# Cross-attention layer followed by a top-4 mixture-of-experts feed-forward layer

A Trainium2 kernel in raw Bass, and a series of changes to it. Each change is traced through the code, then its result is given.

The kernel handles 16 groups of 512 tokens, and each `step` walks 32 slots in which `experts` works on group `g`, `back` on `g + 1` and `front` on `g + 2`. `front` turns and projects the inputs and SP places the q, k and v rows; `back` does scores, softmax, attention output, the second normalisation and the routing; `experts` does the up and down products of 8 experts in 4 chunks each. PE does all matrix products, ScalarE the activations and most PSUM copies, VectorE most elementwise work, and GpSimd the powers, some low-part subtractions and the running sum `acc`. For the projections, the router and the experts, operands are split into a high and a low float32r part and multiplied in three passes. Each engine has its own queue, and only counting semaphores order work between queues, mostly with waits whose counts grow with the group index.

## The inputs

The reference program's inputs, by name, type and shape:

~~~text
x: float32 [128, 64, 128]
ctx_1024: float32 [128, 64, 128]
L0_xattn_Wq: float32 [128, 128]
L0_xattn_Wk: float32 [128, 128]
L0_xattn_Wv: float32 [128, 128]
L0_ffn_router_w: float32 [128, 8]
L0_ffn_up_w: float32 [8, 128, 512]
L0_ffn_down_w: float32 [8, 512, 128]
~~~

## The kernel

This version passes the check below.

~~~python
from contextlib import ExitStack
import concourse.bass as bass
from concourse import mybir
F32 = mybir.dt.float32
F32R = mybir.dt.float32r
ALU = mybir.AluOpType
ACT = mybir.ActivationFunctionType
AX = mybir.AxisListType
P = 128
HEADS = 16
TOPK = 4
EPS = 1e-5
E_BASE = 2.718281828459045
def build(nc, x, ctx_in, wq, wk, wv, router_w, up_w, down_w, out):
    NSEQ, SEQ, D = x.shape
    _, _, HID = up_w.shape
    E = router_w.shape[1]
    DH = D // HEADS
    NORM = float(DH) ** -0.5
    PAIR = 2 * SEQ
    TOK = 512
    PAIRS = TOK // PAIR
    G = NSEQ * SEQ // TOK
    S = 2
    J = HEADS // S
    PARTS = 4
    T = HEADS // 2
    CH = HID // P
    U = E * CH
    HALF = PAIRS * SEQ
    LAG = 3
    TURN_C, NORM1, V_OUT, TURN_X, K_OUT, Q_OUT, V_MOVE = 1, 2, 3, 8, 10, 14, 18
    SCORE_EVERY = 3
    EXP = SCORE_EVERY * PAIRS
    NORM2, TURN_X2, ROUTE = 18, 21, 23
    POWERS = (25, 26, 27, 29)
    W_TURN, OUT = 2, 6
    NH = 4
    POOL_LOW = [slot for slot in range(U) if (slot % 2 and slot not in POWERS) or slot in (6, 10)]
    DVE_LOW = [slot for slot in range(U) if slot not in POOL_LOW]
    assert PAIR == P and D == P and S * 2 * PARTS * DH == P and G % 2 == 0
    x_v = x.rearrange("(g r b) s d -> g (b s) r d", r=PAIRS, b=2)
    c_v = ctx_in.rearrange("(g r b) s d -> g (b s) r d", r=PAIRS, b=2)
    o_v = out.rearrange("(g r b) s d -> g (b s) r d", r=PAIRS, b=2)
    with ExitStack() as stack:
        def sb(name, shape, dt=F32):
            return stack.enter_context(nc.sbuf_tensor(name, shape, dt))
        def ps(name, shape):
            return stack.enter_context(nc.psum_tensor(name, shape, F32))
        def sem(name):
            return stack.enter_context(nc.semaphore(name))
        up_hi = sb("up_hi", [P, E, HID], F32R)
        up_lo = sb("up_lo", [P, E, HID], F32R)
        dn_hi = sb("dn_hi", [P, E, CH, D], F32R)
        dn_lo = sb("dn_lo", [P, E, CH, D], F32R)
        w_hi = sb("w_hi", [P, 3, D], F32R)
        w_lo = sb("w_lo", [P, 3, D], F32R)
        r_raw = sb("r_raw", [P, E])
        r_hi = sb("r_hi", [P, E], F32R)
        r_lo = sb("r_lo", [P, E], F32R)
        ident = sb("ident", [P, P])
        pick = sb("pick", [P, E, P], F32R)
        earlier = sb("earlier", [P, E, E])
        minus_half = sb("minus_half", [P, PAIRS])
        e_base = sb("e_base", [P, E])
        x_in = sb("x_in", [P, 2, PAIRS, D])
        c_in = sb("c_in", [P, PAIRS, D])
        stats = sb("stats", [P, PAIRS, 6])
        mean_var = sb("mean_var", [P, PAIRS, 2])
        var_eps = sb("var_eps", [P, PAIRS])
        rstd = sb("rstd", [P, PAIRS])
        xn = sb("xn", [P, PAIRS, D])
        cT_hi = sb("cT_hi", [P, TOK], F32R)
        cT_lo = sb("cT_lo", [P, TOK], F32R)
        xT_hi = sb("xT_hi", [P, TOK], F32R)
        xT_lo = sb("xT_lo", [P, TOK], F32R)
        q_hi = sb("q_hi", [P, 2, SEQ, PAIRS], F32R)
        q_lo = sb("q_lo", [P, 2, SEQ, PAIRS], F32R)
        k_hi = sb("k_hi", [P, 2, PAIRS, SEQ], F32R)
        k_lo = sb("k_lo", [P, 2, PAIRS, SEQ], F32R)
        v_sb = sb("v_sb", [P, PAIRS, 2, DH * T])
        q_rows = sb("q_rows", [P, J, 2 * SEQ, PAIRS], F32R)
        k_rows = sb("k_rows", [P, J, S, PAIRS, SEQ], F32R)
        v_rows = sb("v_rows", [P, PAIRS, 2, 2, (DH + 1) * T])
        row_max = sb("row_max", [P, HEADS])
        probs = sb("probs", [P, PAIRS, HEADS, SEQ])
        probsT = sb("probsT", [P, T, P])
        inv_sum = sb("inv_sum", [P, HEADS])
        att = sb("att", [P, HEADS, DH])
        x1 = sb("x1", [P, 2, PAIRS, D])
        x2_hi = sb("x2_hi", [P, 2, TOK], F32R)
        x2_lo = sb("x2_lo", [P, 2, TOK], F32R)
        wT = sb("wT", [P, TOK], F32R)
        logit_max = sb("logit_max", [P, PAIRS])
        logits = sb("logits", [P, PAIRS, E])
        expert_p = sb("expert_p", [P, PAIRS, E])
        above = sb("above", [P, PAIRS, E, E])
        same = sb("same", [P, PAIRS, E, E])
        rank = sb("rank", [P, PAIRS, E])
        w_sel = sb("w_sel", [P, PAIRS, E])
        w_sum = sb("w_sum", [P, PAIRS])
        w_inv = sb("w_inv", [P, PAIRS])
        w_norm = sb("w_norm", [P, PAIRS, E])
        w_round = sb("w_round", [P, PAIRS, E], F32R)
        w_split = sb("w_split", [P, PAIRS, 2, E])
        h_full = sb("h_full", [P, NH, TOK])
        w_raw = h_full[:].rearrange("p a m -> p (a m)")[:, 0:3 * D].rearrange("p (i d) -> p i d", i=3)
        h_hi = sb("h_hi", [P, NH, TOK], F32R)
        h_lo = sb("h_lo", [P, NH, TOK], F32R)
        wb = sb("wb", [P, TOK])
        prod = sb("prod", [P, 2, TOK])
        acc = sb("acc", [P, TOK])
        o_sb = sb("o_sb", [P, PAIRS, D])
        p_s = ps("p_s", [P, 2, 512])
        p_t = ps("p_t", [P, 512])
        p_m = ps("p_m", [P, 512])
        p_u = ps("p_u", [P, 2, 512])
        p_y = ps("p_y", [P, 2, 512])
        up_loaded = sem("up_loaded")
        dn_loaded = sem("dn_loaded")
        w_loaded = sem("w_loaded")
        x_loaded = sem("x_loaded")
        c_loaded = sem("c_loaded")
        q_placed = sem("q_placed")
        k_placed = sem("k_placed")
        v_placed = sem("v_placed")
        stored = sem("stored")
        pool_const = sem("pool_const")
        zeroed = sem("zeroed")
        w_turned = sem("w_turned")
        const_step = sem("const_step")
        w_step = sem("w_step")
        up_split = sem("up_split")
        dn_split = sem("dn_split")
        w_split_done = sem("w_split_done")
        pick_ready = sem("pick_ready")
        var_ready = [sem(f"var_ready_{k}") for k in (1, 2)]
        rstd_ready = [sem(f"rstd_ready_{k}") for k in (1, 2)]
        ln_step = [sem(f"ln_step_{k}") for k in (1, 2)]
        xn_ready = [sem(f"xn_ready_{k}") for k in (1, 2)]
        c_turned = sem("c_turned")
        x_turned = sem("x_turned")
        cT_hi_ready = sem("cT_hi_ready")
        cT_lo_ready = sem("cT_lo_ready")
        xT_hi_ready = sem("xT_hi_ready")
        xT_lo_ready = sem("xT_lo_ready")
        k_made = sem("k_made")
        v_made = sem("v_made")
        q_made = sem("q_made")
        k_hi_ready = sem("k_hi_ready")
        k_lo_ready = sem("k_lo_ready")
        v_ready = sem("v_ready")
        q_hi_ready = sem("q_hi_ready")
        q_lo_ready = sem("q_lo_ready")
        scores_ready = sem("scores_ready")
        max_ready = sem("max_ready")
        shifted = sem("shifted")
        exp_done = sem("exp_done")
        turned = sem("turned")
        pT_ready = sem("pT_ready")
        av_done = sem("av_done")
        sums_ready = sem("sums_ready")
        o_read = sem("o_read")
        x1_ready = sem("x1_ready")
        x2_turned = sem("x2_turned")
        x2_hi_ready = sem("x2_hi_ready")
        x2_lo_ready = sem("x2_lo_ready")
        logits_ready = sem("logits_ready")
        route_step = sem("route_step")
        logits_read = sem("logits_read")
        powers = sem("powers")
        ties_marked = sem("ties_marked")
        rank_in = sem("rank_in")
        weights_ready = sem("weights_ready")
        wT_turned = sem("wT_turned")
        round_done = sem("round_done")
        compared = sem("compared")
        wT_ready = sem("wT_ready")
        wb_made = sem("wb_made")
        wb_ready = sem("wb_ready")
        up_done = sem("up_done")
        h_full_ready = sem("h_full_ready")
        h_hi_ready = sem("h_hi_ready")
        h_hi_dve = sem("h_hi_dve")
        h_lo_ready = sem("h_lo_ready")
        h_lo_pool = sem("h_lo_pool")
        down_done = sem("down_done")
        prod_ready = sem("prod_ready")
        acc_ready = sem("acc_ready")
        out_turned = sem("out_turned")
        out_ready = sem("out_ready")
        block = stack.enter_context(nc.Block())
        def f32(ap):
            return ap.bitcast(F32)
        def raw_weights():
            return probs[:].rearrange("p r h k -> p (r h k)")
        def by_group(eng, front, back, experts, drain):
            def step(g, odd, with_experts, with_back, with_front):
                for slot in range(U):
                    if with_experts:
                        experts(g, odd, slot)
                    if with_back:
                        back(g + 1, 1 - odd, slot, with_front)
                    if with_front:
                        front(g + 2, odd, slot)
            step(-2, 0, False, False, True)
            step(-1, 1, False, True, True)
            step(0, 0, True, True, True)
            with eng.Fori(0, (G - 4) // 2) as i:
                step(2 * i + 1, 1, True, True, True)
                step(2 * i + 2, 0, True, True, True)
            step(G - 3, 1, True, True, True)
            step(G - 2, 0, True, True, False)
            step(G - 1, 1, True, False, False)
            drain(G)
        def low_done(eng, g, slot):
            if slot < 0:
                g, slot = g - 1, slot + U
            if slot in POOL_LOW:
                eng.wait_ge(h_lo_pool, len(POOL_LOW) * g + POOL_LOW.index(slot) + 1)
            else:
                eng.wait_ge(h_lo_ready, len(DVE_LOW) * g + DVE_LOW.index(slot) + 1)
        def begun(g, n=1):
            return not isinstance(g, int) or g >= n
        @block.sync
        def _(sp):
            for i, w in enumerate((wk, wv, wq)):
                sp.dma_start(w_raw[:, i, :], w).then_inc(w_loaded, 16)
            sp.dma_start(r_raw[:], router_w).then_inc(w_loaded, 16)
            def spread(rows_of, placed):
                for s in range(S):
                    for b in range(2):
                        for part in range(PARTS):
                            row = 2 * PARTS * DH * s + PARTS * DH * b + DH * part
                            to, src = rows_of(s, b, part, slice(row, row + DH))
                            sp.dma_start(f32(to), f32(src[64 * s:64 * s + 64, b, :, :])).then_inc(placed, 16)
            def load_x_c(g, odd):
                if begun(g):
                    sp.wait_ge(c_turned, g)
                sp.dma_start(c_in[:], c_v[g]).then_inc(c_loaded, 16)
                if begun(g, 2):
                    sp.wait_ge(x1_ready, PAIRS * (g - 1))
                sp.dma_start(x_in[:, odd], x_v[g]).then_inc(x_loaded, 16)
            def front(g, odd, slot):
                if slot == 0 and not begun(g):
                    load_x_c(0, 0)
                    sp.wait_ge(pick_ready, 1)
                    sp.dma_start(raw_weights().rearrange("p (e h) -> p e h", e=E),
                                 up_w.rearrange("e d h -> d e h")).then_inc(up_loaded, 16)
                if slot == K_OUT + 1:
                    if not begun(g):
                        sp.wait_ge(zeroed, 4)
                    sp.wait_ge(k_hi_ready, g + 1)
                    sp.wait_ge(k_lo_ready, g + 1)
                    spread(lambda s, b, part, rows: (k_rows[rows, :, s, :, :], (k_hi, k_lo)[part % 2]), k_placed)
                if slot == Q_OUT + 1:
                    sp.wait_ge(q_hi_ready, g + 1)
                    sp.wait_ge(q_lo_ready, g + 1)
                    spread(lambda s, b, part, rows: (q_rows[rows, :, SEQ * b:SEQ * b + SEQ, :], (q_hi, q_lo)[part // 2]), q_placed)
                if slot == V_MOVE:
                    if begun(g):
                        sp.wait_ge(av_done, PAIRS * g)
                    for hp in range(2):
                        for b in range(2):
                            sp.dma_start(v_rows[64 * hp:64 * hp + 64, :, b, hp, 0:DH * T],
                                         v_sb[64 * b:64 * b + 64, :, hp, :]).then_inc(v_placed, 16)
                    if not (isinstance(g, int) and g == G - 1):
                        load_x_c(g + 1, 1 - odd)
                    if not begun(g):
                        sp.wait_ge(up_split, 2)
                        sp.dma_start(raw_weights().rearrange("p (e c d) -> p e c d", e=E, c=CH),
                                     down_w.rearrange("e (c p) d -> p e c d", p=P)).then_inc(dn_loaded, 16)
            def back(g, odd, slot, beside):
                pass
            def store(g):
                sp.wait_ge(out_ready, g + 1)
                sp.dma_start(o_v[g], o_sb[:]).then_inc(stored, 16)
            def experts(g, odd, slot):
                if slot == OUT + 1 and begun(g):
                    store(g - 1)
            def drain(g):
                store(g - 1)
                sp.wait_ge(stored, 16 * G)
            by_group(sp, front, back, experts, drain)
        @block.gpsimd
        def _(pool):
            sel = probs[:, 0, :, :].rearrange("p h k -> p (h k)").rearrange("p (e m) -> p e m", e=E)
            nc.gpsimd.memset(ident[:], 0.0).then_inc(pool_const, 1)
            nc.gpsimd.memset(earlier[:], 1.0).then_inc(pool_const, 1)
            nc.gpsimd.memset(sel, 0.0).then_inc(pool_const, 1)
            nc.gpsimd.memset(minus_half[:], -0.5)
            nc.gpsimd.memset(e_base[:], E_BASE).then_inc(pool_const, 1)
            pool.wait_ge(pool_const, 4)
            nc.gpsimd.affine_select(out=ident[:], in_=ident[:], compare_op=ALU.not_equal, fill=1.0, base=0,
                                    pattern=[[-1, P]], channel_multiplier=1).then_inc(pool_const, 1)
            nc.gpsimd.affine_select(out=earlier[:], in_=earlier[:], compare_op=ALU.is_gt, fill=0.0, base=0,
                                    pattern=[[1, E], [-1, E]], channel_multiplier=0).then_inc(pool_const, 1)
            nc.gpsimd.affine_select(out=sel, in_=sel, compare_op=ALU.not_equal, fill=1.0, base=0,
                                    pattern=[[-1, E], [0, P]], channel_multiplier=1).then_inc(pool_const, 1)
            pool.wait_ge(pool_const, 7)
            nc.gpsimd.affine_select(out=sel, in_=sel, compare_op=ALU.not_equal, fill=1.0, base=-E,
                                    pattern=[[-1, E], [0, P]], channel_multiplier=1).then_inc(pool_const, 1)
            def inv_root(g, k):
                pool.wait_ge(var_ready[k], g + 1)
                nc.gpsimd.tensor_tensor(rstd[:], var_eps[:], minus_half[:], ALU.pow).then_inc(rstd_ready[k], 1)
            def front(g, odd, slot):
                if slot == NORM1:
                    inv_root(g, 0)
            def back(g, odd, slot, beside):
                if slot == NORM2:
                    inv_root(g, 1)
                if slot in POWERS:
                    r = POWERS.index(slot)
                    pool.wait_ge(logits_read, g + 1)
                    nc.gpsimd.tensor_tensor(expert_p[:, r, :], e_base[:], logits[:, r, :], ALU.pow).then_inc(powers, 1)
                if slot == ROUTE + 3:
                    pool.wait_ge(compared, g + 1)
                    nc.gpsimd.tensor_tensor(same[:], same[:], earlier[:].unsqueeze(1).broadcast_to([P, PAIRS, E, E]),
                                            ALU.mult).then_inc(ties_marked, 1)
                    pool.wait_ge(ties_marked, g + 1)
                    nc.gpsimd.tensor_tensor(above[:], above[:], same[:], ALU.add).then_inc(rank_in, 1)
            def add(g, odd, e):
                pool.wait_ge(prod_ready, E * g + e + 1)
                if e >= 2:
                    pool.wait_ge(acc_ready, (E - 1) * g + e - 1)
                nc.gpsimd.tensor_tensor(acc[:], acc[:], prod[:, e % 2, :], ALU.add).then_inc(acc_ready, 1)
            def experts(g, odd, slot):
                if slot in (0, CH) and begun(g):
                    add(g - 1, 1 - odd, E - 2 + slot // CH)
                if slot % CH == 0 and slot // CH >= 3:
                    add(g, odd, slot // CH - 2)
                if slot in POOL_LOW:
                    if slot % 2:
                        pool.wait_ge(h_hi_dve, U // 2 * g + slot // 2 + 1)
                    else:
                        pool.wait_ge(h_hi_ready, U // 2 * g + slot // 2 + 1)
                    nc.gpsimd.tensor_tensor(h_lo[:, slot % NH, :], h_full[:, slot % NH, :], f32(h_hi[:, slot % NH, :]),
                                            ALU.subtract).then_inc(h_lo_pool, 1)
            def drain(g):
                add(g - 1, 1, E - 2)
                add(g - 1, 1, E - 1)
            by_group(pool, front, back, experts, drain)
        @block.scalar
        def _(act):
            def front(g, odd, slot):
                if slot == TURN_C:
                    act.wait_ge(c_turned, g + 1)
                    nc.scalar.copy(cT_hi[:], p_t[:]).then_inc(cT_hi_ready, 1)
                if slot == TURN_X:
                    act.wait_ge(x_turned, g + 1)
                    nc.scalar.copy(xT_hi[:], p_t[:]).then_inc(xT_hi_ready, 1)
                if slot == V_OUT:
                    if begun(g):
                        act.wait_ge(v_placed, 16 * 4 * g)
                    act.wait_ge(v_made, g + 1)
                    nc.scalar.activation(v_sb[:].rearrange("p r h c -> p (r h c)"), p_m[:], ACT.Relu).then_inc(v_ready, 1)
                if slot == K_OUT:
                    if begun(g):
                        act.wait_ge(k_placed, 16 * 2 * S * PARTS * g)
                    act.wait_ge(k_made, g + 1)
                    nc.scalar.activation(k_hi[:], p_t[:].rearrange("p (r b k) -> p b r k", b=2, k=SEQ),
                                         ACT.Relu).then_inc(k_hi_ready, 1)
                if slot == Q_OUT:
                    if begun(g):
                        act.wait_ge(q_placed, 16 * 2 * S * PARTS * g)
                    act.wait_ge(q_made, g + 1)
                    nc.scalar.activation(q_hi[:], p_t[:].rearrange("p (r b k) -> p b k r", b=2, k=SEQ),
                                         ACT.Relu).then_inc(q_hi_ready, 1)
            def back(g, odd, slot, beside):
                if slot == EXP:
                    for r in range(PAIRS):
                        act.wait_ge(shifted, PAIRS * g + r + 1)
                        nc.scalar.activation(probs[:, r, :, :], probs[:, r, :, :], ACT.Exp, scale=NORM).then_inc(exp_done, 1)
                if EXP + 3 <= slot < EXP + 1 + PAIRS:
                    r = slot - EXP - 1
                    act.wait_ge(turned, PAIRS * g + r + 1)
                    act.wait_ge(av_done, PAIRS * g + r)
                    nc.scalar.copy(probsT[:].rearrange("p t m -> p (t m)"),
                                   p_s[:].rearrange("p s m -> p (s m)")).then_inc(pT_ready, 1)
                if slot == TURN_X2:
                    act.wait_ge(x2_turned, g + 1)
                    nc.scalar.copy(x2_hi[:, odd, :], p_t[:]).then_inc(x2_hi_ready, 1)
            def spread_weight(g, e):
                act.wait_ge(wb_made, E * g + e + 1)
                if e or begun(g):
                    act.wait_ge(prod_ready, E * g + e)
                nc.scalar.copy(wb[:], p_y[:, (e + 1) % 2, :]).then_inc(wb_ready, 1)
            def experts(g, odd, slot):
                if slot % CH == 1:
                    if slot > CH:
                        spread_weight(g, slot // CH - 1)
                    elif begun(g):
                        spread_weight(g - 1, E - 1)
                if slot == W_TURN + 1:
                    act.wait_ge(wT_turned, g + 1)
                    nc.scalar.copy(wT[0:2 * E, :], p_m[0:2 * E, :]).then_inc(wT_ready, 1)
                act.wait_ge(up_done, U * g + slot + 1)
                if slot >= NH or begun(g):
                    low_done(act, g, slot - NH)
                nc.scalar.activation(h_full[:, slot % NH, :], p_u[:, slot % 2, :], ACT.Gelu_apprx_tanh).then_inc(h_full_ready, 1)
                if slot % 2 == 0:
                    if slot >= NH or begun(g):
                        act.wait_ge(down_done, U * g + slot - NH + 1)
                    nc.scalar.activation(h_hi[:, slot % NH, :], p_u[:, slot % 2, :], ACT.Gelu_apprx_tanh).then_inc(h_hi_ready, 1)
            def drain(g):
                spread_weight(g - 1, E - 1)
            by_group(act, front, back, experts, drain)
        @block.vector
        def _(dve):
            nc.vector.memset(f32(q_rows[:]), 0.0).then_inc(zeroed, 1)
            nc.vector.memset(v_rows[:], 0.0).then_inc(zeroed, 1)
            nc.vector.memset(f32(wT[:]), 0.0).then_inc(zeroed, 1)
            nc.vector.memset(f32(k_rows[:]), 0.0).then_inc(zeroed, 1)
            dve.wait_ge(zeroed, 4)
            for hp in range(2):
                for r in range(PAIRS):
                    nc.vector.memset(v_rows[64 * hp:64 * hp + 64, r, :, hp, DH * T:], 1.0).then_inc(const_step, 1)
            dve.wait_ge(pool_const, 8)
            nc.vector.tensor_copy(pick[:].rearrange("p e m -> p (e m)"),
                                  probs[:, 0, :, :].rearrange("p h k -> p (h k)")).then_inc(pick_ready, 1)
            dve.wait_ge(w_turned, 1)
            for i in range(3):
                w = p_m[:, i * D:(i + 1) * D]
                w = w.rearrange("p (t h d) -> p h d t", h=2, d=DH) if i == 1 else w.rearrange("p (j s d) -> p s d j", s=S, d=DH)
                to = lambda t: t[:, i, :].rearrange("p (a b c) -> p a b c", a=2, b=DH)
                nc.vector.tensor_copy(to(w_hi), w).then_inc(w_step, 1)
                dve.wait_ge(w_step, i + 1)
                nc.vector.tensor_tensor(to(w_lo), w, f32(to(w_hi)), ALU.subtract).then_inc(w_split_done, 1)
            nc.vector.tensor_copy(r_hi[:], r_raw[:]).then_inc(w_step, 1)
            dve.wait_ge(w_step, 4)
            nc.vector.tensor_tensor(r_lo[:], r_raw[:], f32(r_hi[:]), ALU.subtract).then_inc(w_split_done, 1)
            def split_weights():
                raw = raw_weights()
                for loaded, hi, lo, done in ((up_loaded, up_hi[:].rearrange("p e h -> p (e h)"), up_lo[:].rearrange("p e h -> p (e h)"), up_split),
                                             (dn_loaded, dn_hi[:].rearrange("p e c d -> p (e c d)"), dn_lo[:].rearrange("p e c d -> p (e c d)"), dn_split)):
                    dve.wait_ge(loaded, 16)
                    nc.vector.tensor_copy(hi, raw).then_inc(done, 1)
                    dve.wait_ge(done, 1)
                    nc.vector.tensor_tensor(lo, raw, f32(hi), ALU.subtract).then_inc(done, 1)
                dve.wait_ge(dn_split, 2)
            def moments(g, k, src):
                for r in range(PAIRS):
                    i = nc.vector.bn_stats(stats[:, r, :], src[:, r, :])
                i.then_inc(ln_step[k], 1)
                dve.wait_ge(ln_step[k], 2 * g + 1)
                nc.vector.memset(var_eps[:], 0.0)
                for r in range(PAIRS):
                    i = nc.vector.bn_aggr(mean_var[:, r, :], stats[:, r, :])
                i.then_inc(ln_step[k], 1)
                dve.wait_ge(ln_step[k], 2 * g + 2)
                nc.vector.tensor_scalar(var_eps[:], mean_var[:, :, 1], EPS, None, ALU.add).then_inc(var_ready[k], 1)
            def normalise(g, k, src):
                dve.wait_ge(rstd_ready[k], g + 1)
                for r in range(PAIRS):
                    i = nc.vector.tensor_scalar(xn[:, r, :], src[:, r, :], mean_var[:, r, 0:1], rstd[:, r:r + 1],
                                                ALU.subtract, ALU.mult)
                i.then_inc(xn_ready[k], 1)
            def front(g, odd, slot):
                if slot == NORM1:
                    dve.wait_ge(x_loaded, 16 * (g + 1))
                    moments(g, 0, x_in[:, odd])
                if slot == NORM1 + 3:
                    if begun(g, 2):
                        dve.wait_ge(x2_turned, g - 1)
                    normalise(g, 0, x_in[:, odd])
                if slot == TURN_C:
                    dve.wait_ge(cT_hi_ready, g + 1)
                    nc.vector.tensor_tensor(cT_lo[:], p_t[:], f32(cT_hi[:]), ALU.subtract).then_inc(cT_lo_ready, 1)
                if slot == TURN_X:
                    dve.wait_ge(xT_hi_ready, g + 1)
                    nc.vector.tensor_tensor(xT_lo[:], p_t[:], f32(xT_hi[:]), ALU.subtract).then_inc(xT_lo_ready, 1)
                if slot == K_OUT:
                    dve.wait_ge(k_hi_ready, g + 1)
                    for b in range(2):
                        i = nc.vector.scalar_tensor_tensor(
                            out=k_lo[:, b, :, :], in0=p_t[:].rearrange("p (r b k) -> p b r k", b=2, k=SEQ)[:, b, :, :],
                            scalar=0.0, in1=f32(k_hi[:, b, :, :]), op0=ALU.max, op1=ALU.subtract)
                    i.then_inc(k_lo_ready, 1)
                if slot == Q_OUT:
                    dve.wait_ge(q_hi_ready, g + 1)
                    nc.vector.scalar_tensor_tensor(
                        out=q_lo[:].rearrange("p b k r -> p (b k) r"), in0=p_t[:].rearrange("p (r m) -> p m r", r=PAIRS),
                        scalar=0.0, in1=f32(q_hi[:]).rearrange("p b k r -> p (b k) r"), op0=ALU.max,
                        op1=ALU.subtract).then_inc(q_lo_ready, 1)
                if slot == U - 1 and not begun(g):
                    split_weights()
            def back(g, odd, slot, beside):
                if slot < EXP and slot % SCORE_EVERY < 2:
                    r = slot // SCORE_EVERY
                    sc = p_s[:].rearrange("p s (j k) -> p (s j) k", k=SEQ)
                    if slot % SCORE_EVERY == 0:
                        dve.wait_ge(scores_ready, PAIRS * g + r + 1)
                        nc.vector.tensor_reduce(row_max[:], sc, AX.X, ALU.max).then_inc(max_ready, 1)
                    else:
                        dve.wait_ge(max_ready, PAIRS * g + r + 1)
                        nc.vector.tensor_tensor(probs[:, r, :, :], sc, row_max[:].unsqueeze(2).broadcast_to([P, HEADS, SEQ]),
                                                ALU.subtract).then_inc(shifted, 1)
                if slot == EXP:
                    for r in range(2):
                        dve.wait_ge(turned, PAIRS * g + r + 1)
                        if r or begun(g):
                            dve.wait_ge(av_done, PAIRS * g + r)
                        nc.vector.tensor_copy(probsT[:].rearrange("p t m -> p (t m)"),
                                              p_s[:].rearrange("p s m -> p (s m)")).then_inc(pT_ready, 1)
                if slot == EXP or EXP + 2 < slot < EXP + 2 + PAIRS:
                    r = max(slot - EXP - 2, 0)
                    dve.wait_ge(av_done, PAIRS * g + r + 1)
                    o = p_m[:, 0:T * 4 * (DH + 1)].rearrange("p (t b h d) -> p b t h d", t=T, b=2, h=2)
                    inv = inv_sum[:].rearrange("p (t h) -> p t h", h=2)
                    for b in range(2):
                        rows = slice(64 * b, 64 * b + 64)
                        i = nc.vector.reciprocal(inv[rows], o[rows, b, :, :, DH])
                    i.then_inc(sums_ready, 1)
                    dve.wait_ge(sums_ready, PAIRS * g + r + 1)
                    for b in range(2):
                        rows = slice(64 * b, 64 * b + 64)
                        i = nc.vector.tensor_tensor(att[rows].rearrange("p (t h) d -> p t h d", h=2), o[rows, b, :, :, 0:DH],
                                                    inv[rows].unsqueeze(3).broadcast_to([64, T, 2, DH]), ALU.mult)
                    i.then_inc(o_read, 1)
                    dve.wait_ge(o_read, PAIRS * g + r + 1)
                    nc.vector.tensor_tensor(x1[:, odd, r, :], x_in[:, odd, r, :], att[:].rearrange("p h d -> p (h d)"),
                                            ALU.add).then_inc(x1_ready, 1)
                if slot == NORM2:
                    dve.wait_ge(x1_ready, PAIRS * (g + 1))
                    moments(g, 1, x1[:, odd])
                if slot == NORM2 + 1:
                    dve.wait_ge(x_turned, g + 1 + beside)
                    normalise(g, 1, x1[:, odd])
                if slot == TURN_X2:
                    dve.wait_ge(x2_hi_ready, g + 1)
                    nc.vector.tensor_tensor(x2_lo[:, odd, :], p_t[:], f32(x2_hi[:, odd, :]), ALU.subtract).then_inc(x2_lo_ready, 1)
                if slot == ROUTE + 1:
                    dve.wait_ge(logits_ready, g + 1)
                    lg = p_m[:, 0:PAIRS * E].rearrange("p (r e) -> p r e", e=E)
                    nc.vector.tensor_reduce(logit_max[:], lg, AX.X, ALU.max).then_inc(route_step, 1)
                    dve.wait_ge(route_step, 6 * g + 1)
                    nc.vector.tensor_tensor(logits[:], lg, logit_max[:].unsqueeze(2).broadcast_to([P, PAIRS, E]),
                                            ALU.subtract).then_inc(logits_read, 1)
                if slot == ROUTE + 2:
                    dve.wait_ge(logits_read, g + 1)
                    other = logits[:].unsqueeze(2).broadcast_to([P, PAIRS, E, E])
                    own = logits[:].unsqueeze(3).broadcast_to([P, PAIRS, E, E])
                    nc.vector.tensor_tensor(above[:], other, own, ALU.is_gt)
                    nc.vector.tensor_tensor(same[:], other, own, ALU.is_equal).then_inc(compared, 1)
                if slot == ROUTE + 5:
                    dve.wait_ge(rank_in, g + 1)
                    nc.vector.tensor_reduce(rank[:], above[:], AX.X, ALU.add).then_inc(route_step, 1)
                if slot == ROUTE + 7:
                    dve.wait_ge(powers, PAIRS * (g + 1))
                    dve.wait_ge(route_step, 6 * g + 2)
                    nc.vector.scalar_tensor_tensor(out=w_sel[:].rearrange("p r e -> p (r e)"), in0=rank[:].rearrange("p r e -> p (r e)"),
                                                   scalar=TOPK - 0.5, in1=expert_p[:].rearrange("p r e -> p (r e)"),
                                                   op0=ALU.is_lt, op1=ALU.mult).then_inc(route_step, 1)
                    dve.wait_ge(route_step, 6 * g + 3)
                    nc.vector.tensor_reduce(w_sum[:], w_sel[:], AX.X, ALU.add).then_inc(route_step, 1)
                if slot == ROUTE + 8:
                    dve.wait_ge(route_step, 6 * g + 4)
                    nc.vector.reciprocal(w_inv[:], w_sum[:]).then_inc(route_step, 1)
                    dve.wait_ge(route_step, 6 * g + 5)
                    nc.vector.tensor_tensor(w_norm[:], w_sel[:], w_inv[:].unsqueeze(2).broadcast_to([P, PAIRS, E]),
                                            ALU.mult).then_inc(route_step, 1)
                    dve.wait_ge(route_step, 6 * g + 6)
                    nc.vector.tensor_copy(w_round[:], w_norm[:]).then_inc(round_done, 1)
                    dve.wait_ge(round_done, g + 1)
                    nc.vector.tensor_copy(w_split[:, :, 0, :], f32(w_round[:]))
                    nc.vector.tensor_tensor(w_split[:, :, 1, :], w_norm[:], f32(w_round[:]), ALU.subtract).then_inc(weights_ready, 1)
            def weigh(g, odd, e):
                dve.wait_ge(down_done, U * g + CH * (e + 1))
                dve.wait_ge(wb_ready, E * g + e + 1)
                if e >= 3:
                    dve.wait_ge(acc_ready, (E - 1) * g + e - 2)
                elif e in (1, 2) and begun(g):
                    dve.wait_ge(acc_ready, (E - 1) * g)
                to = acc[:] if e == 0 else prod[:, e % 2, :]
                nc.vector.tensor_tensor(to, p_y[:, e % 2, :], wb[:], ALU.mult).then_inc(prod_ready, 1)
            def residual(g, odd):
                dve.wait_ge(out_turned, g + 1)
                if begun(g):
                    dve.wait_ge(stored, 16 * g)
                nc.vector.tensor_tensor(o_sb[:].rearrange("p r d -> p (r d)"), p_t[:],
                                        x1[:, odd].rearrange("p r d -> p (r d)"), ALU.add).then_inc(out_ready, 1)
            def experts(g, odd, slot):
                first = not begun(g)
                if slot % CH == 3:
                    if slot > CH:
                        weigh(g, odd, slot // CH - 1)
                    elif not first:
                        weigh(g - 1, 1 - odd, E - 1)
                dve.wait_ge(h_full_ready, U * g + slot + 1)
                if slot % 2:
                    if slot >= NH or not first:
                        dve.wait_ge(down_done, U * g + slot - NH + 1)
                    nc.vector.tensor_copy(h_hi[:, slot % NH, :], h_full[:, slot % NH, :]).then_inc(h_hi_dve, 1)
                if slot in DVE_LOW:
                    if slot % 2:
                        dve.wait_ge(h_hi_dve, U // 2 * g + slot // 2 + 1)
                    else:
                        dve.wait_ge(h_hi_ready, U // 2 * g + slot // 2 + 1)
                    nc.vector.tensor_tensor(h_lo[:, slot % NH, :], h_full[:, slot % NH, :], f32(h_hi[:, slot % NH, :]),
                                            ALU.subtract).then_inc(h_lo_ready, 1)
                if slot == OUT and not first:
                    residual(g - 1, 1 - odd)
            def drain(g):
                weigh(g - 1, 1, E - 1)
                residual(g - 1, 1)
            by_group(dve, front, back, experts, drain)
        @block.tensor
        def _(pe):
            pe.wait_ge(w_loaded, 64)
            pe.wait_ge(pool_const, 5)
            for i in range(3):
                mm = nc.tensor.transpose(p_m[:, i * D:(i + 1) * D], w_raw[:, i, :], ident[:])
            mm.then_inc(w_turned, 1)
            pe.wait_ge(w_split_done, 4)
            def three(out, lhs_hi, lhs_lo, rhs_hi, rhs_lo, start=True, stop=True):
                nc.tensor.matmul(out, lhs_hi, rhs_hi, start=start, stop=False)
                nc.tensor.matmul(out, lhs_hi, rhs_lo, start=False, stop=False)
                return nc.tensor.matmul(out, lhs_lo, rhs_hi, start=False, stop=stop)
            def turn(bank, src):
                for r in range(4):
                    mm = nc.tensor.transpose(bank[:, r * P:(r + 1) * P], src[:, r, :], ident[:])
                return mm
            def front(g, odd, slot):
                if slot == TURN_C:
                    pe.wait_ge(c_loaded, 16 * (g + 1))
                    if begun(g, 2):
                        pe.wait_ge(x2_hi_ready, g - 1)
                        pe.wait_ge(x2_lo_ready, g - 1)
                    turn(p_t, c_in).then_inc(c_turned, 1)
                if slot == TURN_X:
                    pe.wait_ge(xn_ready[0], g + 1)
                    if begun(g, 3):
                        pe.wait_ge(out_ready, g - 2)
                    turn(p_t, xn).then_inc(x_turned, 1)
                if slot == V_OUT:
                    pe.wait_ge(cT_hi_ready, g + 1)
                    pe.wait_ge(cT_lo_ready, g + 1)
                    if begun(g, 2):
                        pe.wait_ge(wT_ready, g - 1)
                    for r in range(PAIRS):
                        tok = slice(r * P, (r + 1) * P)
                        mm = three(p_m[:, tok], cT_hi[:, tok], cT_lo[:, tok], w_hi[:, 1, :], w_lo[:, 1, :])
                    mm.then_inc(v_made, 1)
                if slot == K_OUT:
                    pe.wait_ge(xT_hi_ready, g + 1)
                    pe.wait_ge(xT_lo_ready, g + 1)
                    three(p_t[:], w_hi[:, 0, :], w_lo[:, 0, :], cT_hi[:], cT_lo[:]).then_inc(k_made, 1)
                if slot == Q_OUT:
                    pe.wait_ge(k_hi_ready, g + 1)
                    pe.wait_ge(k_lo_ready, g + 1)
                    three(p_t[:], w_hi[:, 2, :], w_lo[:, 2, :], xT_hi[:], xT_lo[:]).then_inc(q_made, 1)
            def back(g, odd, slot, beside):
                if slot < EXP and slot % SCORE_EVERY == 0:
                    r = slot // SCORE_EVERY
                    if r == 0:
                        if begun(g):
                            pe.wait_ge(pT_ready, PAIRS * g)
                        pe.wait_ge(k_placed, 16 * 2 * S * PARTS * (g + 1))
                        pe.wait_ge(q_placed, 16 * 2 * S * PARTS * (g + 1))
                    else:
                        pe.wait_ge(shifted, PAIRS * g + r)
                    for j in range(J):
                        mm = nc.tensor.matmul(p_s[:, j // 4, j % 4 * S * SEQ:(j % 4 + 1) * S * SEQ], q_rows[:, j, :, r],
                                              k_rows[:, j, :, r, :], start=True, stop=True)
                    mm.then_inc(scores_ready, 1)
                if EXP + 2 <= slot < EXP + 2 + PAIRS:
                    r = slot - EXP - 2
                    pe.wait_ge(pT_ready, PAIRS * g + r + 1)
                    if r == 0:
                        pe.wait_ge(v_placed, 16 * 4 * (g + 1))
                        if beside:
                            pe.wait_ge(v_ready, g + 2)
                    else:
                        pe.wait_ge(o_read, PAIRS * g + r)
                    vr = v_rows[:, r, :, :, :].rearrange("p b h (d t) -> p (b h) d t", t=T)
                    w = 4 * (DH + 1)
                    for t in range(T):
                        mm = nc.tensor.matmul(p_m[:, t * w:(t + 1) * w], probsT[:, t, :], vr[:, :, :, t], start=True, stop=True)
                    mm.then_inc(av_done, 1)
                if EXP + 1 <= slot < EXP + 1 + PAIRS:
                    r = slot - EXP - 1
                    if r == 0:
                        pe.wait_ge(shifted, PAIRS * (g + 1))
                    pe.wait_ge(exp_done, PAIRS * g + r + 1)
                    for t in range(T):
                        mm = nc.tensor.transpose(p_s[:, t // 4, t % 4 * P:(t % 4 + 1) * P],
                                                 probs[:, r, 2 * t:2 * t + 2, :].rearrange("p h k -> p (h k)"), ident[:])
                    mm.then_inc(turned, 1)
                if slot == TURN_X2:
                    pe.wait_ge(xn_ready[1], g + 1)
                    if beside:
                        pe.wait_ge(q_hi_ready, g + 2)
                        pe.wait_ge(q_lo_ready, g + 2)
                    turn(p_t, xn).then_inc(x2_turned, 1)
                if slot == ROUTE:
                    pe.wait_ge(x2_hi_ready, g + 1)
                    pe.wait_ge(x2_lo_ready, g + 1)
                    pe.wait_ge(o_read, PAIRS * (g + 1))
                    for r in range(PAIRS):
                        tok = slice(r * P, (r + 1) * P)
                        mm = three(p_m[:, r * E:(r + 1) * E], x2_hi[:, odd, tok], x2_lo[:, odd, tok], r_hi[:], r_lo[:])
                    mm.then_inc(logits_ready, 1)
            def down(g, unit):
                e, c = unit // CH, unit % CH
                if unit % 2:
                    pe.wait_ge(h_hi_dve, U // 2 * g + unit // 2 + 1)
                else:
                    pe.wait_ge(h_hi_ready, U // 2 * g + unit // 2 + 1)
                low_done(pe, g, unit)
                if c == 0 and (e or begun(g)):
                    pe.wait_ge(wb_ready, E * g + e)
                three(p_y[:, e % 2, :], dn_hi[:, e, c, :], dn_lo[:, e, c, :], h_hi[:, unit % NH, :], h_lo[:, unit % NH, :],
                      start=(c == 0), stop=(c == CH - 1)).then_inc(down_done, 1)
            def turn_out(g, odd):
                pe.wait_ge(acc_ready, (E - 1) * (g + 1))
                turn(p_t, acc[:].rearrange("p (r m) -> p r m", r=PAIRS)).then_inc(out_turned, 1)
            def spread_weight(g, odd, e):
                if e == 0:
                    pe.wait_ge(wT_ready, g + 1)
                if e or begun(g):
                    pe.wait_ge(prod_ready, E * g + e)
                nc.tensor.matmul(p_y[:, (e + 1) % 2, :], pick[:, e, :], wT[:], start=True, stop=True).then_inc(wb_made, 1)
            def experts(g, odd, slot):
                first = not begun(g)
                e, c = slot // CH, slot % CH
                if slot == 0:
                    pe.wait_ge(x2_lo_ready, g + 1)
                    pe.wait_ge(x2_hi_ready, g + 1)
                    if first:
                        pe.wait_ge(dn_split, 2)
                if slot >= 2 or not first:
                    if slot % 2:
                        pe.wait_ge(h_full_ready, U * g + slot - 1)
                    else:
                        pe.wait_ge(h_hi_ready, U // 2 * g + slot // 2)
                hid = slice(c * P, (c + 1) * P)
                three(p_u[:, slot % 2, :], up_hi[:, e, hid], up_lo[:, e, hid], x2_hi[:, odd, :], x2_lo[:, odd, :]).then_inc(up_done, 1)
                if slot >= LAG:
                    down(g, slot - LAG)
                elif not first:
                    down(g - 1, U + slot - LAG)
                if c == 0:
                    if e:
                        spread_weight(g, odd, e - 1)
                    elif not first:
                        spread_weight(g - 1, 1 - odd, E - 1)
                if slot == W_TURN:
                    pe.wait_ge(weights_ready, g + 1)
                    for r in range(PAIRS):
                        mm = nc.tensor.transpose(p_m[0:2 * E, r * P:(r + 1) * P],
                                                 w_split[:, r, :, :].rearrange("p a e -> p (a e)"), ident[:])
                    mm.then_inc(wT_turned, 1)
                if slot == OUT and not first:
                    turn_out(g - 1, 1 - odd)
            def drain(g):
                down(g - 1, U - LAG)
                spread_weight(g - 1, 1, E - 1)
                for unit in range(U - LAG + 1, U):
                    down(g - 1, unit)
                turn_out(g - 1, 1)
            by_group(pe, front, back, experts, drain)
_INS = ['x', 'ctx_1024', 'L0_xattn_Wq', 'L0_xattn_Wk', 'L0_xattn_Wv', 'L0_ffn_router_w', 'L0_ffn_up_w', 'L0_ffn_down_w']
_OUTS = [((128, 64, 128), 'float32')]
def kernel(**inputs):
    import numpy as _np
    import concourse.bacc as _bacc
    from concourse import mybir as _mybir
    from concourse.bass_utils import run_bass_kernel_spmd as _run
    nc = _bacc.Bacc("TRN2", target_bir_lowering=False, num_devices=1)
    arrays, args = {}, []
    for name in _INS:
        a = _np.ascontiguousarray(inputs[name])
        arrays[f"in_{name}_dram"] = a
        args.append(nc.dram_tensor(f"in_{name}_dram", a.shape, _mybir.dt.from_np(a.dtype), kind="ExternalInput").ap())
    for i, (shape, dtype) in enumerate(_OUTS):
        dt = _mybir.dt.from_np(_np.dtype(dtype))
        args.append(nc.dram_tensor(f"out_{i}_dram", shape, dt, kind="ExternalOutput").ap())
    build(nc, *args)
    r = _run(nc, [arrays], core_ids=[0])
    return r.results[0]["out_0_dram"]
~~~

## The check

Each version is built for the chip and then run in the instruction-level simulator with its race detector on. The run must end, and the outputs must be finite and agree with the reference within bounds. A version can fail by a data race (a PSUM bank conflict among them), a semaphore race, a deadlock, NaN or inf, wrong values, a read of memory that it has not written, or a refusal by the build. The simulator fills memory that was never written with NaN and refuses most reads of bytes that still belong to an earlier tile.

## Change 1, to the kernel above

~~~diff
--- before.py
+++ after.py
@@ -628,13 +628,11 @@
                         pe.wait_ge(x2_lo_ready, g - 1)
                     turn(p_t, c_in).then_inc(c_turned, 1)
                 if slot == TURN_X:
+                    pe.wait_ge(cT_hi_ready, g + 1)
+                    pe.wait_ge(cT_lo_ready, g + 1)
                     pe.wait_ge(xn_ready[0], g + 1)
-                    if begun(g, 3):
-                        pe.wait_ge(out_ready, g - 2)
                     turn(p_t, xn).then_inc(x_turned, 1)
                 if slot == V_OUT:
-                    pe.wait_ge(cT_hi_ready, g + 1)
-                    pe.wait_ge(cT_lo_ready, g + 1)
                     if begun(g, 2):
                         pe.wait_ge(wT_ready, g - 1)
                     for r in range(PAIRS):
@@ -644,6 +642,8 @@
                 if slot == K_OUT:
                     pe.wait_ge(xT_hi_ready, g + 1)
                     pe.wait_ge(xT_lo_ready, g + 1)
+                    if begun(g, 3):
+                        pe.wait_ge(out_ready, g - 2)
                     three(p_t[:], w_hi[:, 0, :], w_lo[:, 0, :], cT_hi[:], cT_lo[:]).then_inc(k_made, 1)
                 if slot == Q_OUT:
                     pe.wait_ge(k_hi_ready, g + 1)
@@ -663,8 +663,8 @@
                         mm = nc.tensor.matmul(p_s[:, j // 4, j % 4 * S * SEQ:(j % 4 + 1) * S * SEQ], q_rows[:, j, :, r],
                                               k_rows[:, j, :, r, :], start=True, stop=True)
                     mm.then_inc(scores_ready, 1)
-                if EXP + 2 <= slot < EXP + 2 + PAIRS:
-                    r = slot - EXP - 2
+                if EXP + 1 <= slot < EXP + 1 + PAIRS:
+                    r = slot - EXP - 1
                     pe.wait_ge(pT_ready, PAIRS * g + r + 1)
                     if r == 0:
                         pe.wait_ge(v_placed, 16 * 4 * (g + 1))
~~~

On the PE queue, the waits on `cT_hi_ready` and `cT_lo_ready` move from `V_OUT` to `TURN_X`, the `out_ready` wait moves to `K_OUT`, and the `av_done` matmuls come one slot earlier. Two things are to be checked: whether the `V_OUT` matmuls read `cT_hi` and `cT_lo` only after both are written, and whether each `pT_ready` wait follows the transposes that raise `turned` for that `r`.

In `step(-2, 0, False, False, True)` only `front` of group 0 runs. On the PE queue slot 1 issues `turn(p_t, c_in).then_inc(c_turned, 1)`, and slot 3 issues `three(p_m[:, tok], cT_hi[:, tok], ...)`. The first write of `cT_hi` is ScalarE's `nc.scalar.copy(cT_hi[:], p_t[:])`, which itself waits for `c_turned` of 1. Both `cT` waits now stand at slot 8, and `begun(g, 2)` is false for group 0, so between those two PE instructions no wait on ScalarE remains. The `V_OUT` matmul reads `cT_hi` before anything has been written there.

The attention matmuls for `r` now share slot 13 + `r` with the transposes and stand above them. They wait for `pT_ready` of `PAIRS * g + r + 1`; that copy waits for the equal count of `turned`, which the transposes below would raise. This circle is a second fault, but `back` first runs in `step(-1, ...)`, after slot 3 of the step before. The late `out_ready` wait is no third fault: from group 3 on, PE's slot 8 first waits in `spread_weight` for a `prod_ready` count that VectorE raises at slot 7, behind `residual`. The read of unwritten `cT_hi` is met first.

Verdict: it reads memory that it has not written, or goes out of bounds.

Result: the version read memory that it had not written, or went out of bounds.

~~~text
RuntimeError: Attempt to read data for sbuf tensor cT_hi (id: 27) accessed memory that's uninitialized
~~~

## Change 2, to the kernel above

~~~diff
--- before.py
+++ after.py
@@ -330,10 +330,7 @@
                 if slot % CH == 0 and slot // CH >= 3:
                     add(g, odd, slot // CH - 2)
                 if slot in POOL_LOW:
-                    if slot % 2:
-                        pool.wait_ge(h_hi_dve, U // 2 * g + slot // 2 + 1)
-                    else:
-                        pool.wait_ge(h_hi_ready, U // 2 * g + slot // 2 + 1)
+                    pool.wait_ge(h_hi_dve, U // 2 * g + slot // 2 + 1)
                     nc.gpsimd.tensor_tensor(h_lo[:, slot % NH, :], h_full[:, slot % NH, :], f32(h_hi[:, slot % NH, :]),
                                             ALU.subtract).then_inc(h_lo_pool, 1)
             def drain(g):
~~~

The GpSimd low-part subtraction now waits on `h_hi_dve` for every slot of `POOL_LOW`, the even slots 6 and 10 included. Two things are to be checked: whether the `h_hi_dve` count awaited at slots 6 and 10 implies that ScalarE has written that slot's `h_hi`, and whether VectorE can reach that count without needing the `h_lo` which GpSimd still holds back.

The awaited count is `16 * g + 4` at slot 6 and `16 * g + 6` at slot 10. VectorE raises `h_hi_dve` at odd slots, so these are its copies at slots 7 and 11. The slot 7 copy waits for `h_full_ready` of `32 * g + 8`, raised by ScalarE's activation directly behind slot 6's `h_hi`; between slots 10 and 11 only `K_OUT`'s activation lies. By the Trainium skill's "PSUM — Partial Sum Buffer", ScalarE's queue is strict FIFO, and `h_full_ready` is raised here by a later activation, so `h_hi` is written. The copies also wait for `down_done` of `32 * g + 4` and `32 * g + 8`, so units 2 and 6 have finished reading `h_lo[:, 2, :]`.

`h_lo` of slot 6 is first awaited by `down` unit 6 at PE slot 9 and by ScalarE's slot 10. VectorE's slot 7 needs only units through 3. `h_lo` of slot 10 is awaited at PE slot 13 and ScalarE slot 14; VectorE's slot 11 needs units through 7. GpSimd's next subtractions, slots 7 and 11, wait for these same counts with no `add` between, so no circle arises.

Verdict: it passes the check.

Result: the version passed the check.

## Change 3, to the kernel above

~~~diff
--- before.py
+++ after.py
@@ -29,7 +29,7 @@
     U = E * CH
     HALF = PAIRS * SEQ
     LAG = 3
-    TURN_C, NORM1, V_OUT, TURN_X, K_OUT, Q_OUT, V_MOVE = 1, 2, 3, 8, 10, 14, 18
+    TURN_C, NORM1, V_OUT, TURN_X, K_OUT, Q_OUT, V_MOVE = 1, 2, 3, 8, 10, 12, 18
     SCORE_EVERY = 3
     EXP = SCORE_EVERY * PAIRS
     NORM2, TURN_X2, ROUTE = 18, 21, 23
@@ -739,7 +739,7 @@
                     down(g, slot - LAG)
                 elif not first:
                     down(g - 1, U + slot - LAG)
-                if c == 0:
+                if c == 1:
                     if e:
                         spread_weight(g, odd, e - 1)
                     elif not first:
@@ -753,10 +753,10 @@
                 if slot == OUT and not first:
                     turn_out(g - 1, 1 - odd)
             def drain(g):
-                down(g - 1, U - LAG)
-                spread_weight(g - 1, 1, E - 1)
-                for unit in range(U - LAG + 1, U):
+                for unit in range(U - LAG, U):
                     down(g - 1, unit)
+                    if unit == U - 2:
+                        spread_weight(g - 1, 1, E - 1)
                 turn_out(g - 1, 1)
             by_group(pe, front, back, experts, drain)
 _INS = ['x', 'ctx_1024', 'L0_xattn_Wq', 'L0_xattn_Wk', 'L0_xattn_Wv', 'L0_ffn_router_w', 'L0_ffn_up_w', 'L0_ffn_down_w']
~~~

`Q_OUT` moves from slot 14 to slot 12, and the PE issues `spread_weight` one slot later, with the drain reordered to match. Two things are to be checked: whether VectorE, which serves the `EXP` work of slot 12 before `q_lo`, holds up nothing the PE needs to raise `turned` and `av_done`, and whether `p_y[:, (e + 1) % 2, :]` is free whenever `spread_weight` writes it.

At slot 12 VectorE runs `back` before `front`: its two `probsT` copies wait for `turned` of `4 * g + 1` and `4 * g + 2` and `av_done` of `4 * g + 1`, and `q_lo` follows. PE raises these at slots 13 and 14. Up to there it needs `shifted` and `k_lo_ready` from VectorE's slot 10, `exp_done` from ScalarE's slot 12 ahead of `q_hi`, and `pT_ready` from the first copy. Its expert work needs `h_hi_dve` and `prod_ready` raised by VectorE's slot 11. Nothing there lies behind `q_lo`, which PE awaits only at slot 21.

`spread_weight` for expert `e` now comes at slot `4e + 5`. Its wait for `prod_ready` of `8 * g + e` follows the `weigh` of expert `e - 1`, the bank's last reader. The next writer, `down` unit `4e + 4`, comes at slot `4e + 7` and waits for `wb_ready` of `8 * g + e + 1`. Units of expert `e` accumulate in the other bank, and the Trainium skill's "PSUM — Partial Sum Buffer" limits a start's clearing to its own bank. Expert 7 runs at slot 1, before `W_TURN` leads to a new `wT`; the drain keeps that order with units 29, 30, the weight, then 31.

Verdict: it passes the check.

Result: the version passed the check.

## Change 4, to the kernel above

~~~diff
--- before.py
+++ after.py
@@ -628,6 +628,8 @@
                         pe.wait_ge(x2_lo_ready, g - 1)
                     turn(p_t, c_in).then_inc(c_turned, 1)
                 if slot == TURN_X:
+                    pe.wait_ge(cT_hi_ready, g + 1)
+                    pe.wait_ge(cT_lo_ready, g + 1)
                     pe.wait_ge(xn_ready[0], g + 1)
                     if begun(g, 3):
                         pe.wait_ge(out_ready, g - 2)
@@ -751,6 +753,9 @@
                                                  w_split[:, r, :, :].rearrange("p a e -> p (a e)"), ident[:])
                     mm.then_inc(wT_turned, 1)
                 if slot == OUT and not first:
+                    if not isinstance(g, int) or g < G - 2:
+                        pe.wait_ge(cT_hi_ready, g + 3)
+                        pe.wait_ge(cT_lo_ready, g + 3)
                     turn_out(g - 1, 1 - odd)
             def drain(g):
                 down(g - 1, U - LAG)
~~~

The PE queue gains waits on `cT_hi_ready` and `cT_lo_ready` before the `TURN_X` transposes and, while a front group remains, before `turn_out`. Two things are to be checked: whether the count `g + 3` at `OUT` is reached by work that does not itself depend on `turn_out`, and whether the guard `g < G - 2` admits exactly the steps in which a front group runs.

Step `g` runs `front` on group `g + 2`, whose `cT_hi_ready` and `cT_lo_ready` counts are `g + 3`. PE turns `c_in` at slot 1, and ScalarE's copy and VectorE's subtraction answer in their own slot 1. VectorE's wait for `out_turned` comes only at slot 6, and SP queued that `c_in` load at slot 18 of the step before, ahead of the `store` at slot 7. On the PE queue `V_OUT` at slot 3 already waits for both semaphores at this same count, so at slot 6 the new waits are met before `turn_out` is issued. The added waits at slot 8 repeat the `g + 1` of slot 3 for the same front group.

With `G` = 16, `with_front` is true for steps -2 to 13. `turn_out` is reached from step 1, since step 0 is `first`. Steps 1 to 12 come from `Fori`, where `g` is not an `int`, and they always wait. Step 13 satisfies 13 < 14 and asks for 16, the count of group 15. Steps 14 and 15 fail the guard; 16 groups raise exactly 16, so no wait asks for more.

Verdict: it passes the check.

Result: the version passed the check.

## Change 5, on top of change 3

~~~diff
--- before.py
+++ after.py
@@ -386,7 +386,7 @@
                     act.wait_ge(prod_ready, E * g + e)
                 nc.scalar.copy(wb[:], p_y[:, (e + 1) % 2, :]).then_inc(wb_ready, 1)
             def experts(g, odd, slot):
-                if slot % CH == 1:
+                if slot % CH == 2:
                     if slot > CH:
                         spread_weight(g, slot // CH - 1)
                     elif begun(g):
~~~

ScalarE now copies the spread weight into `wb` at `slot % CH == 2`, one slot later than before. Two things are to be checked: whether the weight in `p_y[:, (e + 1) % 2, :]` stays intact until that copy has read it, and whether `wb_ready` can still rise before `down` and `weigh` wait on it, without a cycle among PE, ScalarE and VectorE.

PE issues `spread_weight` for expert `e` at slot `4e + 5` into `p_y[:, (e + 1) % 2, :]`, and ScalarE copies it at slot `4e + 6`, where `slot // CH - 1` is `e`. Of `p_y`, PE's slot `4e + 6` writes only the other bank, through `down` unit `4e + 3`. The weight's bank is next written by unit `4e + 4` at slot `4e + 7`; with `c == 0` it waits for `wb_ready` of `8 * g + e + 1`, which that copy raises. Expert 7's weight goes out at slot 1 of the next group and is copied at slot 2, and unit 0 at slot 3 waits for `8 * g`.

The copy waits for `wb_made`, raised at PE's slot `4e + 5`, and for `prod_ready` of `8 * g + e`, raised by VectorE at slot `4e + 3`. PE's up products at slots `4e + 5` to `4e + 7` need ScalarE results of slots `4e + 3` to `4e + 5`, all queued ahead of the copy. `weigh` at VectorE's slot `4e + 7` needs the copy and unit `4e + 3` from PE's slot `4e + 6`. Each of these dependencies points to an earlier slot, so they close no cycle.

Verdict: it passes the check.

Result: the version passed the check.

## Change 6, on top of change 4

~~~diff
--- before.py
+++ after.py
@@ -36,7 +36,7 @@
     POWERS = (25, 26, 27, 29)
     W_TURN, OUT = 2, 6
     NH = 4
-    POOL_LOW = [slot for slot in range(U) if (slot % 2 and slot not in POWERS) or slot in (6, 10)]
+    POOL_LOW = [slot for slot in range(1, U, 2) if slot not in POWERS] + [6, 10]
     DVE_LOW = [slot for slot in range(U) if slot not in POOL_LOW]
     assert PAIR == P and D == P and S * 2 * PARTS * DH == P and G % 2 == 0
     x_v = x.rearrange("(g r b) s d -> g (b s) r d", r=PAIRS, b=2)
~~~

`POOL_LOW` is built as the odd slots outside `POWERS` followed by 6 and 10, so it holds the same slots in a different order. Two things are to be checked: whether `POOL_LOW.index(slot) + 1` in `low_done` equals the number of `h_lo_pool` increments made through that slot, and whether the counts awaited for slots 6 and 10 are reachable before their waiters proceed.

The list now reads 1, 3, 5, 7, up to 23, then 31, 6, 10: fifteen entries. GpSimd still walks the slots upward and raises `h_lo_pool` at 1, 3, 5, 6, 7, 9, 10 and so on. `low_done` asks for `POOL_LOW.index(slot) + 1`, which is 14 for slot 6, although that subtraction is the fourth, and 15 for slot 10, although it is the seventh. Slot 7 errs the other way: it asks for 4, which slot 6 already supplies, so its readers could pass before its `h_lo` is written.

In step 0 PE's slot 9 issues the up product, bringing `up_done` to 10, and then `down(0, 6)` waits for `h_lo_pool` of 14. GpSimd has raised 6, through slot 9, and at slot 10 waits for `h_hi_ready` of 6. ScalarE has raised 5, through slot 8, and at slot 10 waits for `up_done` of 11. That product is PE's slot 10, queued behind `down(0, 6)`. The circle is closed. Unit 7's short count belongs to PE's slot 10, which is never reached.

Verdict: it deadlocks.

Result: the version deadlocked.

~~~text
DeadlockException: Deadlock detected!
simulate(): machine quiescent with 39 timeline(s) still parked — deadlock:
  core 0 I-1023: parked on SemWait { wait: SyncWait { sync_type: semaphore, id: 166, ant_name: Some("up_done"), wait_mode: sem_ge_imm, wait_value: Some(11), wait_reg: None }, receive_overhead_ns: 4 }
  core 0 I-152: parked on SemWait { wait: SyncWait { sync_type: semaphore, id: 135, ant_name: Some("k_hi_ready"), wait_mode: sem_ge_imm, wait_value: Some(3), wait_reg: None }, receive_overhead_ns: 0 }
  core 0 I-2645: parked on SemWait { wait: SyncWait { sync_type: semaphore, id: 140, ant_name: Some("scores_ready"), wait_mode: sem_ge_imm, wait_value: Some(8), wait_reg: None }, receive_overhead_ns: 7 }
[cut]
~~~

## Change 7, on top of change 4

~~~diff
--- before.py
+++ after.py
@@ -628,8 +628,6 @@
                         pe.wait_ge(x2_lo_ready, g - 1)
                     turn(p_t, c_in).then_inc(c_turned, 1)
                 if slot == TURN_X:
-                    pe.wait_ge(cT_hi_ready, g + 1)
-                    pe.wait_ge(cT_lo_ready, g + 1)
                     pe.wait_ge(xn_ready[0], g + 1)
                     if begun(g, 3):
                         pe.wait_ge(out_ready, g - 2)
~~~

The PE waits on `cT_hi_ready` and `cT_lo_ready` are removed from `TURN_X`, while those at `V_OUT` and before `turn_out` stay. Two things are to be checked: whether the `V_OUT` waits precede `turn(p_t, xn)` in the PE queue for every group with the same counts, and whether every read of `p_t` by `residual` is finished before `turn(p_t, xn)` overwrites it.

`V_OUT` is slot 3 and `TURN_X` slot 8 of the same `front(g, odd, slot)`, and `step` walks the slots upward, so each of the 16 groups meets `V_OUT` first on the PE queue. There PE waits for `cT_hi_ready` and `cT_lo_ready` of `g + 1`, the counts the removed lines named. ScalarE's copy and VectorE's subtraction raise them after reading the turned `c_in` from `p_t`, so those reads are over before PE passes slot 3, and the transposes at slot 8 come later.

Front group `g` runs in step `g - 2`. At slot 6 of that step `turn_out` handles group `g - 3`, and its `residual` raises `out_ready` to `g - 2`, which PE still awaits at slot 8. Fronts 0 to 2 skip this wait, but steps -2 to 0 issue no `turn_out`; fronts 3 to 15, in steps 1 to 13, all wait. Step 14 has no front: its next `turn(p_t, xn)` is `TURN_X2`, awaiting `xn_ready[1]` of 16 from VectorE's slot 19, thirteen slots behind `residual` in that FIFO queue. Step 15 and the drain issue none.

Verdict: it passes the check.

Result: the version passed the check.
